# One-hot construction and accumulate order on the vector engine in `add_up`, with the matching tensor-engine wait

A Trainium2 kernel in raw Bass, reviewed for correctness before it was run.

## The reference

~~~python
import numpy as np
import jax
import jax.numpy as jnp
def _softmax(x, axis=-1):
    return jax.nn.softmax(x, axis=axis)
def _gelu(x):
    return jax.nn.gelu(x, approximate=True)
def _silu(x):
    return jax.nn.silu(x)
def _sigmoid(x):
    return jax.nn.sigmoid(x)
def _layernorm(x, axis=-1, eps=1e-05):
    m = jnp.mean(x, axis=axis, keepdims=True)
    v = jnp.var(x, axis=axis, keepdims=True)
    return (x - m) / jnp.sqrt(v + eps)
def _scatter_add(tgt, idx, src, axis=0):
    return tgt.at[idx].add(src)
def _segment_sum(src, seg, n):
    return jax.ops.segment_sum(src, seg, n)
kernel_name = 'mk_gnn_preln_d2_gnn_r8_2cf044'
def setup_inputs(seed: int=0):
    np.random.seed(seed)
    _w = jnp.asarray
    def _rec_inputs():
        import jax
        import jax.numpy as jnp
        _gk = jax.random.key(seed)
        x = -0.0003713 + 1 * jax.random.normal(jax.random.fold_in(_gk, 1), (12500, 128), jnp.float32)
        src = jax.random.randint(jax.random.fold_in(_gk, 2), (200000,), 0, 12500, jnp.int32)
        dst = jnp.minimum((12500 * jax.random.uniform(jax.random.fold_in(_gk, 3), (200000,)) ** 2.0).astype(jnp.int32), 99999)
        _o = jnp.argsort(dst, stable=True)
        src = src[_o]
        dst = dst[_o]
        edge_attr_64 = 0.000149146 + 1.0001 * jax.random.normal(jax.random.fold_in(_gk, 11), (200000, 64), jnp.float32)
        edge_weight = jax.random.uniform(jax.random.fold_in(_gk, 13), (200000,), jnp.float32, 0.0, 999.998)
        node_vec = jax.random.uniform(jax.random.fold_in(_gk, 14), (12500,), jnp.float32, 0.0, 999.994)
        return (x, src, dst, edge_attr_64, edge_weight, node_vec)
    x, src, dst, edge_attr_64, edge_weight, node_vec = _rec_inputs()
    def _L0_gnn_setup():
        import jax, jax.numpy as jnp
        import numpy as np
        N = 12500
        E = 80000
        IN_CH = 128
        OUT_CH = 128
        MSG_DIM = 64
        TIME_DIM = 64
        EDGE_DIM = MSG_DIM + TIME_DIM
        HEADS = 4
        def _linear_params(key, fan_in, fan_out, bias=True, scale=0.02):
            k1, k2 = jax.random.split(key)
            W = jax.random.normal(k1, (fan_in, fan_out), jnp.float32) * scale
            if bias:
                b = jax.random.normal(k2, (fan_out,), jnp.float32) * scale
                return (W, b)
            return W
        def transformer_conv(x, src, dst, edge_attr, Wq, bq, Wk, bk, Wv, bv, We, Wskip, bskip):
            n = x.shape[0]
            HC = Wq.shape[1]
            C = HC // HEADS
            q = (x @ Wq + bq).reshape(n, HEADS, C)
            k = (x @ Wk + bk).reshape(n, HEADS, C)
            v = (x @ Wv + bv).reshape(n, HEADS, C)
            e = (edge_attr @ We).reshape(-1, HEADS, C)
            k_j = k[src] + e
            v_j = v[src] + e
            alpha = jnp.einsum('ehc,ehc->eh', q[dst], k_j) / jnp.sqrt(jnp.float32(C))
            amax = jax.ops.segment_max(alpha, dst, num_segments=n)
            expa = jnp.exp(alpha - amax[dst])
            denom = jax.ops.segment_sum(expa, dst, num_segments=n)
            attn = expa / (denom[dst] + 1e-16)
            out = jax.ops.segment_sum(attn[:, :, None] * v_j, dst, num_segments=n)
            out = out.reshape(n, HC)
            return out + x @ Wskip + bskip
        key = jax.random.key(seed)
        ks = jax.random.split(key, 16)
        inp = {'x': jax.random.normal(ks[0], (N, IN_CH), jnp.float32), 'last_update': jax.random.uniform(ks[1], (N,), jnp.float32) * 1000.0, 't': jax.random.uniform(ks[2], (E,), jnp.float32) * 1000.0, 'msg': jax.random.normal(ks[3], (E, MSG_DIM), jnp.float32), 'edge_index': jax.random.randint(ks[4], (2, E), 0, N, jnp.int64)}
        inp['Wt'], inp['bt'] = _linear_params(ks[5], 1, TIME_DIM)
        HC1 = HEADS * (IN_CH // 4)
        inp['Wq1'], inp['bq1'] = _linear_params(ks[6], IN_CH, HC1)
        inp['Wk1'], inp['bk1'] = _linear_params(ks[7], IN_CH, HC1)
        inp['Wv1'], inp['bv1'] = _linear_params(ks[8], IN_CH, HC1)
        inp['We1'] = _linear_params(ks[9], EDGE_DIM, HC1, bias=False)
        inp['Wskip1'], inp['bskip1'] = _linear_params(ks[10], IN_CH, HC1)
        HC2 = HEADS * (OUT_CH // 4)
        inp['Wq2'], inp['bq2'] = _linear_params(ks[11], IN_CH, HC2)
        inp['Wk2'], inp['bk2'] = _linear_params(ks[12], IN_CH, HC2)
        inp['Wv2'], inp['bv2'] = _linear_params(ks[13], IN_CH, HC2)
        inp['We2'] = _linear_params(ks[14], EDGE_DIM, HC2, bias=False)
        inp['Wskip2'], inp['bskip2'] = _linear_params(ks[15], IN_CH, HC2)
        return inp
    _L0_gnn_all = _L0_gnn_setup()
    _L0_gnn_in = {k: v for k, v in _L0_gnn_all.items() if k in ('Wt', 'bt', 'Wq1', 'bq1', 'Wk1', 'bk1', 'Wv1', 'bv1', 'We1', 'Wskip1', 'bskip1', 'Wq2', 'bq2', 'Wk2', 'bk2', 'Wv2', 'bv2', 'We2', 'Wskip2', 'bskip2')}
    del _L0_gnn_all
    def _L1_gnn_setup():
        import jax, jax.numpy as jnp
        import numpy as np
        NUM_LAYERS = 3
        HIDDEN = 128
        N_NODES = 6250
        N_EDGES = 75000
        key = jax.random.key(seed)
        ks = jax.random.split(key, 5)
        x = jax.random.normal(ks[0], (N_NODES, HIDDEN), dtype=jnp.float32)
        edge_index = jax.random.randint(ks[1], (2, N_EDGES), 0, N_NODES, dtype=jnp.int32)
        scale = 1.0 / np.sqrt(HIDDEN)
        Wl = jax.random.uniform(ks[2], (NUM_LAYERS, HIDDEN, HIDDEN), jnp.float32, -scale, scale)
        bl = jnp.zeros((NUM_LAYERS, HIDDEN), dtype=jnp.float32)
        Wr = jax.random.uniform(ks[3], (NUM_LAYERS, HIDDEN, HIDDEN), jnp.float32, -scale, scale)
        return {'x': x, 'edge_index': edge_index, 'Wl': Wl, 'bl': bl, 'Wr': Wr}
    _L1_gnn_all = _L1_gnn_setup()
    _L1_gnn_in = {k: v for k, v in _L1_gnn_all.items() if k in ('Wl', 'bl', 'Wr')}
    del _L1_gnn_all
    return {'x': x, 'src': src, 'dst': dst, 'edge_attr_64': edge_attr_64, 'edge_weight': edge_weight, 'node_vec': node_vec, 'L0_gnn_Wt': _L0_gnn_in['Wt'], 'L0_gnn_bt': _L0_gnn_in['bt'], 'L0_gnn_Wq1': _L0_gnn_in['Wq1'], 'L0_gnn_bq1': _L0_gnn_in['bq1'], 'L0_gnn_Wk1': _L0_gnn_in['Wk1'], 'L0_gnn_bk1': _L0_gnn_in['bk1'], 'L0_gnn_Wv1': _L0_gnn_in['Wv1'], 'L0_gnn_bv1': _L0_gnn_in['bv1'], 'L0_gnn_We1': _L0_gnn_in['We1'], 'L0_gnn_Wskip1': _L0_gnn_in['Wskip1'], 'L0_gnn_bskip1': _L0_gnn_in['bskip1'], 'L0_gnn_Wq2': _L0_gnn_in['Wq2'], 'L0_gnn_bq2': _L0_gnn_in['bq2'], 'L0_gnn_Wk2': _L0_gnn_in['Wk2'], 'L0_gnn_bk2': _L0_gnn_in['bk2'], 'L0_gnn_Wv2': _L0_gnn_in['Wv2'], 'L0_gnn_bv2': _L0_gnn_in['bv2'], 'L0_gnn_We2': _L0_gnn_in['We2'], 'L0_gnn_Wskip2': _L0_gnn_in['Wskip2'], 'L0_gnn_bskip2': _L0_gnn_in['bskip2'], 'L1_gnn_Wl': _L1_gnn_in['Wl'], 'L1_gnn_bl': _L1_gnn_in['bl'], 'L1_gnn_Wr': _L1_gnn_in['Wr']}
def reference(x, src, dst, edge_attr_64, edge_weight, node_vec, L0_gnn_Wt, L0_gnn_bt, L0_gnn_Wq1, L0_gnn_bq1, L0_gnn_Wk1, L0_gnn_bk1, L0_gnn_Wv1, L0_gnn_bv1, L0_gnn_We1, L0_gnn_Wskip1, L0_gnn_bskip1, L0_gnn_Wq2, L0_gnn_bq2, L0_gnn_Wk2, L0_gnn_bk2, L0_gnn_Wv2, L0_gnn_bv2, L0_gnn_We2, L0_gnn_Wskip2, L0_gnn_bskip2, L1_gnn_Wl, L1_gnn_bl, L1_gnn_Wr):
    import jax
    import jax.numpy as jnp
    def _L0_gnn_ref(x, last_update, t, msg, edge_index, Wt, bt, Wq1, bq1, Wk1, bk1, Wv1, bv1, We1, Wskip1, bskip1, Wq2, bq2, Wk2, bk2, Wv2, bv2, We2, Wskip2, bskip2):
        import jax, jax.numpy as jnp
        import numpy as np
        N = 12500
        E = 80000
        IN_CH = 128
        OUT_CH = 128
        MSG_DIM = 64
        TIME_DIM = 64
        EDGE_DIM = MSG_DIM + TIME_DIM
        HEADS = 4
        def _linear_params(key, fan_in, fan_out, bias=True, scale=0.02):
            k1, k2 = jax.random.split(key)
            W = jax.random.normal(k1, (fan_in, fan_out), jnp.float32) * scale
            if bias:
                b = jax.random.normal(k2, (fan_out,), jnp.float32) * scale
                return (W, b)
            return W
        def transformer_conv(x, src, dst, edge_attr, Wq, bq, Wk, bk, Wv, bv, We, Wskip, bskip):
            n = x.shape[0]
            HC = Wq.shape[1]
            C = HC // HEADS
            q = (x @ Wq + bq).reshape(n, HEADS, C)
            k = (x @ Wk + bk).reshape(n, HEADS, C)
            v = (x @ Wv + bv).reshape(n, HEADS, C)
            e = (edge_attr @ We).reshape(-1, HEADS, C)
            k_j = k[src] + e
            v_j = v[src] + e
            alpha = jnp.einsum('ehc,ehc->eh', q[dst], k_j) / jnp.sqrt(jnp.float32(C))
            amax = jax.ops.segment_max(alpha, dst, num_segments=n)
            expa = jnp.exp(alpha - amax[dst])
            denom = jax.ops.segment_sum(expa, dst, num_segments=n)
            attn = expa / (denom[dst] + 1e-16)
            out = jax.ops.segment_sum(attn[:, :, None] * v_j, dst, num_segments=n)
            out = out.reshape(n, HC)
            return out + x @ Wskip + bskip
        src, dst = (edge_index[0], edge_index[1])
        rel_t = last_update[src] - t
        rel_t_enc = jnp.cos(rel_t[:, None] * Wt[0][None, :] + bt)
        edge_attr = jnp.concatenate([rel_t_enc, msg], axis=-1)
        h = transformer_conv(x, src, dst, edge_attr, Wq1, bq1, Wk1, bk1, Wv1, bv1, We1, Wskip1, bskip1)
        return transformer_conv(h, src, dst, edge_attr, Wq2, bq2, Wk2, bk2, Wv2, bv2, We2, Wskip2, bskip2)
    def _L1_gnn_ref(x, edge_index, Wl, bl, Wr):
        import jax, jax.numpy as jnp
        import numpy as np
        NUM_LAYERS = 3
        HIDDEN = 128
        N_NODES = 6250
        N_EDGES = 75000
        src = edge_index[0]
        dst = edge_index[1]
        n = x.shape[0]
        deg = jax.ops.segment_sum(jnp.ones(src.shape[0], dtype=x.dtype), dst, num_segments=n)
        inv_deg = (1.0 / jnp.maximum(deg, 1.0))[:, None]
        h = x
        for i in range(NUM_LAYERS):
            agg = jax.ops.segment_sum(h[src], dst, num_segments=n) * inv_deg
            h = agg @ Wl[i].T + bl[i] + h @ Wr[i].T
            if i < NUM_LAYERS - 1:
                h = jax.nn.relu(h)
        return h
    edge_index = jnp.stack([src, dst])
    h = jnp.maximum(_layernorm(x, axis=-1), 0.0)
    x = x + _L0_gnn_ref(h, node_vec, edge_weight, edge_attr_64, edge_index, L0_gnn_Wt, L0_gnn_bt, L0_gnn_Wq1, L0_gnn_bq1, L0_gnn_Wk1, L0_gnn_bk1, L0_gnn_Wv1, L0_gnn_bv1, L0_gnn_We1, L0_gnn_Wskip1, L0_gnn_bskip1, L0_gnn_Wq2, L0_gnn_bq2, L0_gnn_Wk2, L0_gnn_bk2, L0_gnn_Wv2, L0_gnn_bv2, L0_gnn_We2, L0_gnn_Wskip2, L0_gnn_bskip2)
    h = jnp.maximum(_layernorm(x, axis=-1), 0.0)
    x = x + _L1_gnn_ref(h, edge_index, L1_gnn_Wl, L1_gnn_bl, L1_gnn_Wr)
    return x
_drawn_inputs = setup_inputs
def setup_inputs(seed=0):
    import zlib
    import numpy as np
    out = dict(_drawn_inputs(seed))
    spreads = {'L1_gnn_bl': (0.0, 0.1)}
    factors = {'L0_gnn_bt': 64.0,
     'L0_gnn_Wq1': 8.0,
     'L0_gnn_bq1': 64.0,
     'L0_gnn_Wk1': 8.0,
     'L0_gnn_bk1': 64.0,
     'L0_gnn_bv1': 8.0,
     'L0_gnn_bskip1': 8.0,
     'L0_gnn_Wq2': 37.357,
     'L0_gnn_bq2': 64.0,
     'L0_gnn_Wk2': 42.146,
     'L0_gnn_bk2': 64.0,
     'L0_gnn_bv2': 2.781,
     'L0_gnn_bskip2': 3.132}
    for name, (base, spread) in spreads.items():
        noise = np.random.default_rng([zlib.crc32(name.encode()), seed]).standard_normal(out[name].shape)
        drawn = base * np.exp(spread * noise) if base else spread * noise
        out[name] = jnp.asarray(drawn.astype(out[name].dtype))
    for name, factor in factors.items():
        out[name] = (out[name] * factor).astype(out[name].dtype)
    return out
~~~

## The kernel before

This version passed the check below.

Parts that the change does not touch are left out, as marked.

~~~python
from contextlib import ExitStack, contextmanager
import concourse.bass as bass
from concourse import mybir
F32 = mybir.dt.float32
BF16 = mybir.dt.bfloat16
I32 = mybir.dt.int32
ALU = mybir.AluOpType
ACT = mybir.ActivationFunctionType
AX = mybir.AxisListType
D = 128
HEADS = 4
C = D // HEADS
MSG = 64
EP = 128
NP = 125
GR = 4
NG = 16
UNROLL = 8
RING = 4
PR = 4
KVW = 2 * D + 4
ACW = D + HEADS
BIG = 1.0e30
ROUND = 12582912.0
TWO_PI = 6.283185
INV_TWO_PI = 0.15915494309189535
class Shapes:
    def __init__(self, x, src):
# ... lines 29 to 34 left out
        self.G = self.I // GR
        assert self.N % NP == 0 and self.NB % 4 == 0 and self.NQ <= 128
class Store:
    pass
class Chain:
    def __init__(self, engine, sem):
        self.engine, self.sem, self.n = engine, sem, 0
    def link(self, instruction):
        self.n += 1
        instruction.then_inc(self.sem, 1)
        self.engine.wait_ge(self.sem, self.n)
def at_least(engine, sem, value):
    if not isinstance(value, int) or value > 0:
        engine.wait_ge(sem, value)
def reached(n, back=0):
    return not isinstance(n, int) or n - back >= 0
def pipeline(engine, count, lag, step):
    for n in range(UNROLL):
# ... lines 53 to 61 left out
def phase(nc, k):
    made = []
    def sem(name):
        made.append(nc.alloc_semaphore(name=k.tag + name))
# ... lines 66 to 70 left out
def constants(nc, k):
    with phase(nc, k) as (c, sem):
# ... lines 73 to 85 left out
        def _(dve):
            dve.wait_ge(made, 4)
            dve.tensor_copy(k.ident_b[:, :], k.ident[:, :])
            dve.tensor_copy(k.node_iota[:, :], k.node_iota_i[:, :]).then_inc(cast, 1)
            dve.wait_ge(cast, 1)
            dve.tensor_copy(k.node_iota_b[:, :], k.node_iota[:, :]).then_inc(cast, 1)
            dve.wait_ge(cast, 2)
def item_tables(nc, k, s, a):
    NQ, T, I = s.NQ, s.T, s.I
    SL = NG * EP
    with phase(nc, k) as (c, sem):
        def sb(name, shape, dt=F32):
            return c.enter_context(nc.sbuf_tensor(k.tag + name, shape, dt))
# ... lines 99 to 116 left out
        dst_f = sb("dst_f", [128, NG, EP])
        local = sb("local", [128, NG, EP])
        valid = sb("valid", [128, NG, EP])
        ps_row = c.enter_context(nc.psum_tensor("ps_row", [128, 4, 512], F32))
        ps_t = [c.enter_context(nc.psum_tensor(k.tag + f"ps_t{i}", [128, 4, 128], F32)) for i in range(2)]
# ... lines 122 to 138 left out
        def _(pool):
# ... lines 140 to 143 left out
            for g in range(NG):
                for table, out, done in ((a.dst, dst_q, dst_in), (a.src, src_q, src_in), (a.weight, weight_q, weight_in)):
                    pool.indirect_dma_start(out[0:NQ, g, :], None, table,
                                            bass.IndirectOffsetOnAxis(ap=tile_of_i[0:NQ, g:g + 1], axis=0)).then_inc(done, 16)
        @block.vector
        def _(dve):
# ... lines 150 to 159 left out
            for g in range(NG):
                last = dve.tensor_scalar(junk[0:NQ, :], leave_all[0:NQ, :], item_f[0:NQ, g:g + 1], 0.0,
                                         ALU.is_lt, ALU.add, accum_out=tile_of[0:NQ, g:g + 1])
                ch.link(last)
            ch.link(dve.tensor_scalar(tile_of[0:NQ, :], tile_of[0:NQ, :], float(T - 1), None, ALU.min))
            ch.link(dve.tensor_tensor(block_of[0:NQ, :], item_f[0:NQ, :], tile_of[0:NQ, :], ALU.subtract))
            ch.link(dve.tensor_scalar(block_of[0:NQ, :], block_of[0:NQ, :], float(s.NB), None, ALU.min))
            dve.tensor_copy(tile_of_i[0:NQ, :], tile_of[0:NQ, :])
            dve.tensor_copy(block_of_i[0:NQ, :], block_of[0:NQ, :]).then_inc(tiles_known, 1)
            ch.link(dve.tensor_scalar(base[0:NQ, :], block_of[0:NQ, :], float(NP), None, ALU.mult))
            dve.wait_ge(dst_in, 16 * NG)
            ch.link(dve.tensor_copy(dst_f[0:NQ, :, :], dst_q[0:NQ, :, :]))
            ch.link(dve.tensor_tensor(local[0:NQ, :, :], dst_f[0:NQ, :, :],
                                      base[0:NQ, :].unsqueeze(2).broadcast_to([NQ, NG, EP]), ALU.subtract))
            dve.wait_ge(src_in, 16 * NG)
            dve.tensor_copy(src_f[0:NQ, :, :], src_q[0:NQ, :, :])
            ch.link(dve.tensor_scalar(valid[0:NQ, :, :], local[0:NQ, :, :], 0.0, None, ALU.is_ge))
            ch.link(dve.scalar_tensor_tensor(valid[0:NQ, :, :], local[0:NQ, :, :], float(NP), valid[0:NQ, :, :],
                                             ALU.is_lt, ALU.mult))
            ch.link(dve.scalar_tensor_tensor(local[0:NQ, :, :], local[0:NQ, :, :], 1.0, valid[0:NQ, :, :],
                                             ALU.add, ALU.mult))
            dve.tensor_scalar(local[0:NQ, :, :], local[0:NQ, :, :], -1.0, None, ALU.add).then_inc(local_done, 1)
            ch.link(dve.scalar_tensor_tensor(dst_f[0:NQ, :, :], dst_f[0:NQ, :, :], 1.0, valid[0:NQ, :, :],
                                             ALU.add, ALU.mult))
            ch.link(dve.tensor_scalar(k.key[0:NQ, :], dst_f[0:NQ, :, :].rearrange("q g e -> q (g e)"), -1.0, None, ALU.add))
            dve.wait_ge(placed, NG // 4)
            ch.link(dve.tensor_copy(k.local_b[:, :], k.local[:, :]))
        order = [(t, g4) for t in range(3) for g4 in range(NG // 4)]
        @block.tensor
        def _(pe):
# ... lines 190 to 196 left out
            for j, (t, g4) in enumerate(order):
                table = (local, src_f, weight_q)[t]
                at_least(pe, placed, j - 1)
                for g in range(4):
                    last = pe.transpose(ps_t[j % 2][:, g, 0:NQ], table[0:NQ, 4 * g4 + g, :], k.ident[0:NQ, 0:NQ])
                last.then_inc(turned, 1)
        @block.scalar
        def _(act):
# ... lines 205 to 209 left out
            for j, (t, g4) in enumerate(order):
                table = (k.local, k.src, k.weight)[t]
                act.wait_ge(turned, j + 1)
                act.copy(table[:, 0:I].rearrange("p (q g) -> p g q", g=NG)[:, 4 * g4:4 * g4 + 4, :],
                         ps_t[j % 2][:, :, 0:NQ]).then_inc(placed, 1)
            act.wait_ge(placed, len(order))
def layer_norm(nc, k, s):
    NB = s.NB
    with phase(nc, k) as (c, sem):
        def sb(name, shape, dt=F32):
            return c.enter_context(nc.sbuf_tensor(k.tag + name, shape, dt))
# ... lines 221 to 248 left out
        def _(act):
# ... lines 250 to 252 left out
            with act.Fori(0, NB // 2) as it:
                for u in range(2):
                    b = it * 2 + u
                    row = k.nodes[0:NP, bass.ds(b, 1), 0:D].rearrange("p a d -> p (a d)")
                    act.activation(row, row, ACT.Relu, bias=shift[0:NP, bass.ds(b, 1)],
                                   scale=rstd[0:NP, bass.ds(b, 1)]).then_inc(applied, 1)
            act.wait_ge(applied, NB)
def load_nodes(nc, k, s, a):
    with phase(nc, k) as (c, sem):
        vec_rows = c.enter_context(nc.sbuf_tensor("vec_rows", [128, NP], F32))
        ps = c.enter_context(nc.psum_tensor("ps_vec", [128, 128], F32))
# ... lines 264 to 271 left out
        def _(pe):
            pe.wait_ge(vec_in, 16)
            pe.transpose(ps[0:NP, 0:s.NB], vec_rows[0:s.NB, :], k.ident[0:s.NB, 0:s.NB]).then_inc(turned, 1)
        @block.vector
        def _(dve):
            dve.wait_ge(turned, 1)
            dve.tensor_copy(k.vec[0:NP, :], ps[0:NP, 0:s.NB]).then_inc(copied, 1)
            dve.wait_ge(copied, 1)
def project_nodes(nc, k, s, w):
    NB = s.NB
    with phase(nc, k) as (c, sem):
        def sb(name, shape, dt=F32):
            return c.enter_context(nc.sbuf_tensor(k.tag + name, shape, dt))
# ... lines 285 to 290 left out
        ps_t = [c.enter_context(nc.psum_tensor(k.tag + f"pr_ps_t{i}", [128, 512], F32)) for i in range(PR)]
        ps_p = [c.enter_context(nc.psum_tensor(k.tag + f"pr_ps_p{i}", [128, 512], F32)) for i in range(PR)]
        loaded, stilled, turned, copied, projected, added, vec_put, zeroed = map(
            sem, ["pr_loaded", "pr_stilled", "pr_turned_s", "pr_copied", "pr_projected", "pr_added", "pr_vec_put", "pr_zeroed"])
        kv_out = [sem(f"pr_kv_out{i}") for i in range(PR)]
        skip_out = [sem(f"pr_skip_out{i}") for i in range(PR)]
        block = c.enter_context(nc.Block())
        def steps(engine, step):
            for b in range(2 * PR):
                step(b, b % PR)
            with engine.Fori(2, NB // PR) as it:
                for u in range(PR):
                    step(it * PR + u, u)
        def live(b):
            return not isinstance(b, int) or b < NB
        @block.sync
        def _(sp):
            for i in range(4):
                sp.dma_start(weights[:, D * i:D * i + D], w.weights[i]).then_inc(loaded, 16)
                sp.dma_start(bias[:, D * i:D * i + D], w.biases[i].rearrange("(o d) -> o d", o=1).broadcast_to([128, D])).then_inc(loaded, 16)
            def step(b, u):
                sp.wait_ge(added, b + 1)
                sp.wait_ge(vec_put, b + 1)
                sp.dma_start(k.d_kv.rearrange("(b p) d -> p b d", p=NP)[:, bass.ds(b, 1), :].rearrange("p a d -> p (a d)"),
# ... lines 315 to 322 left out
        def _(pe):
            pe.wait_ge(loaded, 128)
            def step(b, u):
                if live(b):
                    pe.wait_ge(stilled, b + 1)
                    if reached(b, PR):
# ... lines 329 to 331 left out
                if reached(b, 1):
                    m, v = b - 1, (u - 1) % PR
                    pe.wait_ge(copied, m + 1)
                    if reached(m, PR):
                        pe.wait_ge(added, m - PR + 1)
                    pe.matmul(ps_p[v][0:NP, :], turned_sb[:, v, :], weights[:, :], start=True, stop=True).then_inc(projected, 1)
            steps(pe, step)
# ... lines 339 to 359 left out
        def _(dve):
# ... lines 361 to 364 left out
            def step(b, u):
# ... lines 366 to 371 left out
                dve.tensor_tensor(skip[0:NP, u, :], ps_p[u][0:NP, 3 * D:4 * D], bias[0:NP, 3 * D:4 * D],
                                  ALU.add).then_inc(added, 1)
            steps(dve, step)
def edge_scores(nc, k, s, a, w, first):
    NGR = s.G
    lag = 3 if first else 2
    with phase(nc, k) as (c, sem):
        def sb(name, shape, dt=F32):
            return c.enter_context(nc.sbuf_tensor(k.tag + name, shape, dt))
        def psums(name, shape, dt=F32):
            return [c.enter_context(nc.psum_tensor(k.tag + f"{name}{i}", shape, dt)) for i in range(2)]
# ... lines 383 to 390 left out
        idx = sb("es_idx", [128, UNROLL, GR], I32)
        onehot = sb("es_onehot", [128, 2, GR, 128], BF16)
        onehot_t = sb("es_onehot_t", [128, RING, GR, EP])
        key_e = sb("es_key", [128, 2, GR, D])
# ... lines 395 to 409 left out
        gathered = [sem(f"es_gathered{i}") for i in range(UNROLL)]
        onehot_made, onehot_turned, onehot_copied = sem("es_oh_made"), sem("es_oh_turned"), sem("es_oh_copied")
        turns_ready = sem("es_turns_ready")
        rel_made, product_made, arg_made = sem("es_rel_made"), sem("es_product_made"), sem("es_arg_made")
# ... lines 414 to 421 left out
        block = c.enter_context(nc.Block())
        def live(n):
            return not isinstance(n, int) or n < NGR
        def ended(n, back):
            return reached(n, back) and live(n - back)
        @block.gpsimd
        def _(pool):
            def step(n, u):
# ... lines 430 to 433 left out
                for i in range(GR):
                    pool.indirect_dma_start(kv[:, u, i, :], None, k.d_kv,
                                            bass.IndirectOffsetOnAxis(ap=idx[:, u, i:i + 1], axis=0)).then_inc(gathered[u], 16)
            pipeline(pool, NGR, 0, step)
        @block.sync
        def _(sp):
            sp.dma_start(we[:, :], w.edge).then_inc(loaded, 16)
            if first:
                sp.dma_start(wt[:, :], a.wt.broadcast_to([128, MSG])).then_inc(loaded, 16)
                sp.dma_start(bt[:, :], a.bt.rearrange("(o d) -> o d", o=1).broadcast_to([128, MSG])).then_inc(loaded, 16)
            def step(n, u):
                if live(n):
                    v = u % RING
                    if first:
# ... lines 448 to 475 left out
        def _(dve):
            dve.wait_ge(loaded, 48 if first else 16)
            if first:
                dve.tensor_scalar(wt[:, :], wt[:, :], INV_TWO_PI, None, ALU.mult).then_inc(turns_ready, 1)
                dve.tensor_scalar(bt[:, :], bt[:, :], INV_TWO_PI, 0.25, ALU.mult, ALU.add).then_inc(turns_ready, 1)
                dve.wait_ge(turns_ready, 2)
            def step(n, u):
                h = u % 2
                if live(n):
                    if reached(n, 2):
                        dve.wait_ge(onehot_turned, n - 1)
                    dve.tensor_tensor(onehot[:, h, :, 0:NP], k.node_iota_b[:, :].unsqueeze(1).broadcast_to([128, GR, NP]),
                                      k.local_b[:, bass.ds(n * GR, GR)].unsqueeze(2).broadcast_to([128, GR, NP]),
                                      ALU.is_equal).then_inc(onehot_made, 1)
                    if first:
                        dve.wait_ge(gathered[u], uses(n, u, UNROLL, 16 * GR))
# ... lines 492 to 496 left out
                r, o = n - 1, 1 - h
                score, reduce = ended(n, lag), first and ended(n, 1)
                if score:
                    if not first:
                        dve.wait_ge(gathered[v], uses(m, v, UNROLL, 16 * GR))
                    dve.wait_ge(e_done, m + 1)
# ... lines 503 to 513 left out
                if score:
                    dve.wait_ge(q_done, m + 1)
                    dve.wait_ge(key_made, m + 1)
                    dve.tensor_tensor(prod[:, g, :, :], key_e[:, g, :, :], ps_q[g][:, :, :], ALU.mult).then_inc(prod_made, 1)
                if first and live(n):
                    dve.wait_ge(product_made, n + 1)
                    if reached(n, 2):
                        dve.wait_ge(code_made, n - 1)
                    dve.tensor_tensor(arg[:, h, :, :], part[:, h, :, :],
                                      bt[:, :].unsqueeze(1).broadcast_to([128, GR, MSG]), ALU.add).then_inc(arg_made, 1)
                if score:
                    dve.wait_ge(prod_made, m + 1)
# ... lines 526 to 530 left out
        def _(act):
# ... lines 532 to 534 left out
            def step(n, u):
                h = u % 2
                if first and ended(n, 2):
                    m, v, g = n - 2, (u - 2) % RING, h
                    act.wait_ge(attr_turned, m + 1)
# ... lines 540 to 542 left out
                    act.copy(attr_t[:, v, :, :], ps_at[g][:, :, :]).then_inc(attr_copied, 1)
                if first and live(n):
                    act.wait_ge(rel_made, n + 1)
                    if reached(n, 2):
# ... lines 547 to 549 left out
                    last.then_inc(product_made, 1)
                if live(n):
                    act.wait_ge(onehot_turned, n + 1)
                    if reached(n, RING):
                        act.wait_ge(q_done, n - RING + 1)
                    act.copy(onehot_t[0:NP, u % RING, :, :], ps_oh[h][0:NP, :, 0:EP]).then_inc(onehot_copied, 1)
                if first and ended(n, 1):
                    m, v, g = n - 1, (u - 1) % RING, 1 - h
                    act.wait_ge(angle_made, m + 1)
                    if reached(m, RING):
                        act.wait_ge(attr_turned, m - RING + 1)
                    act.activation(attr[:, v, :, 0:MSG], arg[:, g, :, :], ACT.Sin, bias=k.zero[:, :], scale=TWO_PI).then_inc(code_made, 1)
                if live(n):
                    act.wait_ge(gathered[u], uses(n, u, UNROLL, 16 * GR))
                    act.copy(idx[:, u, :], k.src[:, bass.ds((n + UNROLL) * GR, GR)]).then_inc(idx_put, 1)
            pipeline(act, NGR, 2 if first else 0, step)
        @block.tensor
        def _(pe):
            pe.wait_ge(loaded, 48 if first else 16)
            def step(n, u):
                h = u % 2
                if live(n):
                    pe.wait_ge(onehot_made, n + 1)
                    if reached(n, 2):
                        pe.wait_ge(onehot_copied, n - 1)
                    for i in range(GR):
                        last = pe.transpose(ps_oh[h][0:NP, i, 0:EP], onehot[:, h, i, 0:NP], k.ident_b[:, :])
                    last.then_inc(onehot_turned, 1)
                if ended(n, lag - 1):
# ... lines 579 to 588 left out
                    last.then_inc(e_done, 1)
                    _, blocks = nc.values_load_multi_w_load_instructions(
                        k.block_row[0:1, bass.ds(m * GR, GR)], engines=[mybir.EngineType.PE], min_val=0, max_val=s.NB,
                        skip_runtime_bounds_check_because="item_tables holds the blocks in 0 .. NB")
                    pe.wait_ge(onehot_copied, m + 1)
                    if reached(m, 2):
                        pe.wait_ge(prod_made, m - 1)
                    for i in range(GR):
                        last = pe.matmul(ps_q[g][:, i, :], onehot_t[0:NP, v, i, :],
                                         k.query[0:NP, bass.ds(blocks[i], 1), 0:D].rearrange("p a d -> p (a d)"),
                                         start=True, stop=True)
                    last.then_inc(q_done, 1)
                if first and ended(n, 1):
                    m, v, g = n - 1, (u - 1) % RING, 1 - h
                    pe.wait_ge(message_in[v], uses(m, v, RING, 16 * GR))
# ... lines 604 to 610 left out
def softmax_weights(nc, k, s):
    NQ, SL = s.NQ, NG * EP
    with phase(nc, k) as (c, sem):
        def sb(name, shape, dt=F32):
            return c.enter_context(nc.sbuf_tensor(k.tag + name, shape, dt))
# ... lines 616 to 625 left out
        ps_f = [c.enter_context(nc.psum_tensor(k.tag + f"sm_ps_f{i}", [128, HEADS, 128], F32)) for i in range(2)]
        ps_r = [c.enter_context(nc.psum_tensor(k.tag + f"sm_ps_r{i}", [128, 4, 128], F32)) for i in range(3)]
# ... lines 628 to 632 left out
        def _(pe):
            for g in range(NG):
                at_least(pe, put, g - 1)
                for h in range(HEADS):
                    v = k.score[:, :].rearrange("p (q g h) -> p g h q", g=NG, h=HEADS)[:, g, h, :]
# ... lines 638 to 645 left out
            for g in range(NG):
                at_least(pe, back, g - 1)
                for h in range(HEADS):
                    last = pe.transpose(ps_f[g % 2][:, h, 0:NQ], peak[0:NQ, h, EP * g:EP * g + EP], k.ident[0:NQ, 0:NQ])
# ... lines 650 to 664 left out
        def _(dve):
# ... lines 666 to 669 left out
            ch.link(dve.scalar_tensor_tensor(cut[0:NQ, 1:SL], k.key[0:NQ, 1:SL], 0.0, k.key[0:NQ, 0:SL - 1],
                                             ALU.add, ALU.not_equal))
            ch.link(dve.tensor_scalar(cut[0:NQ, 1:SL], cut[0:NQ, 1:SL], -BIG, None, ALU.mult))
            dve.wait_ge(put, NG)
            for h in range(HEADS):
# ... lines 675 to 683 left out
            ch.link(last)
            dve.tensor_tensor(diag[0:NQ, :, 0:NQ], edge[0:NQ, :].unsqueeze(2).broadcast_to([NQ, 10, NQ]),
                              k.ident[0:NQ, 0:NQ].unsqueeze(1).broadcast_to([NQ, 10, NQ]), ALU.mult).then_inc(seam, 1)
            for end in range(2):
                slot = (0, SL - 1)[end]
# ... lines 689 to 709 left out
def add_up(nc, k, s, weighted):
    NGR = s.G
    W = ACW if weighted else D + 1
    ring = RING if weighted else UNROLL
    with phase(nc, k) as (c, sem):
        def sb(name, shape, dt=F32):
            return c.enter_context(nc.sbuf_tensor(k.tag + name, shape, dt))
        rows = sb("au_rows", [128, ring, GR, ACW])
        onehot = sb("au_onehot", [128, 2, GR, 128])
        if weighted:
            value = sb("au_value", [128, ring, GR, D])
        else:
            idx = sb("au_idx", [128, UNROLL, GR], I32)
        ps = [[c.enter_context(nc.psum_tensor(k.tag + f"au_ps{i}{j}", [128, 2, 256], F32)) for j in range(2)] for i in range(4)]
        arrived = [sem(f"au_arrived{i}") for i in range(ring)]
        ones_put, zeroed, idx_put, gather_turn = sem("au_ones_put"), sem("au_zeroed"), sem("au_idx_put"), sem("au_gather_turn")
        onehot_made, scaled, weight_put = sem("au_onehot_made"), sem("au_scaled"), sem("au_weight_put")
        summed, added = sem("au_summed"), sem("au_added")
        block = c.enter_context(nc.Block())
        def live(n):
            return not isinstance(n, int) or n < NGR
        @block.sync
        def _(sp):
            if weighted:
                def step(n, u):
                    if reached(n, ring):
                        sp.wait_ge(scaled, n - ring + 1)
                    sp.dma_start(value[:, u % ring, :, :].rearrange("p a d -> p (a d)"),
                                 k.d_value[bass.ds(n, 1), :, :].rearrange("a p d -> (a p) d")).then_inc(arrived[u % ring], 16)
                pipeline(sp, NGR, 0, step)
        @block.gpsimd
        def _(pool):
            if not weighted:
                pool.memset(rows[:, :, :, D:ACW], 1.0).then_inc(ones_put, 1)
            def step(n, u):
                if weighted:
                    pool.wait_ge(arrived[u % ring], uses(n, u, ring, 16))
                    if reached(n, ring):
                        pool.wait_ge(summed, n - ring + 1)
                    pool.tensor_tensor(rows[:, u % ring, :, 0:D].rearrange("p i (h c) -> p i h c", c=C),
                                       value[:, u % ring, :, :].rearrange("p i (h c) -> p i h c", c=C),
                                       k.score[:, bass.ds(n * (GR * HEADS), GR * HEADS)].rearrange("p (i h) -> p i h", h=HEADS)
                                       .unsqueeze(3).broadcast_to([128, GR, HEADS, C]), ALU.mult).then_inc(scaled, 1)
                else:
                    pool.wait_ge(idx_put, n + 1)
                    if reached(n, ring):
                        pool.wait_ge(summed, n - ring + 1)
                    pool.sem_inc(gather_turn, 1)
                    for i in range(GR):
                        pool.indirect_dma_start(rows[:, u, i, 0:D], None, k.d_node,
                                                bass.IndirectOffsetOnAxis(ap=idx[:, u, i:i + 1], axis=0)).then_inc(arrived[u], 16)
            pipeline(pool, NGR, 0, step)
        @block.scalar
        def _(act):
            half = (s.NB + 1) * ACW // 2
            if weighted:
                for big in (k.big1, k.big2):
                    act.activation(big[:, half:2 * half], k.zero[:, 0:1].broadcast_to([128, half]), ACT.Copy).then_inc(zeroed, 1)
                def step(n, u):
                    if reached(n, ring):
                        act.wait_ge(summed, n - ring + 1)
                    act.copy(rows[:, u % ring, :, D:ACW],
                             k.score[:, bass.ds(n * (GR * HEADS), GR * HEADS)].rearrange("p (i h) -> p i h", h=HEADS)).then_inc(weight_put, 1)
                pipeline(act, NGR, 0, step)
            else:
                act.copy(idx[:, :, :], k.src[:, 0:UNROLL * GR].rearrange("p (r i) -> p r i", i=GR)).then_inc(idx_put, UNROLL)
                act.activation(k.big_acc(weighted)[:, half:2 * half], k.zero[:, 0:1].broadcast_to([128, half]), ACT.Copy).then_inc(zeroed, 1)
                def step(n, u):
                    act.wait_ge(arrived[u], uses(n, u, ring, 16 * GR))
                    act.copy(idx[:, u, :], k.src[:, bass.ds((n + UNROLL) * GR, GR)]).then_inc(idx_put, 1)
                pipeline(act, NGR, 0, step)
        @block.vector
        def _(dve):
            half = (s.NB + 1) * ACW // 2
            dve.memset(k.big_acc(weighted)[:, 0:half], 0.0).then_inc(zeroed, 1)
            if weighted:
                dve.memset(k.big1[:, 0:half], 0.0).then_inc(zeroed, 1)
            accs = (k.nodes, k.query) if weighted else (k.acc(weighted),)
            dve.wait_ge(zeroed, 2 * len(accs))
            def step(n, u):
                blocks = None
                if reached(n, 2):
                    m, g = n - 2, (u - 2) % 4
                    _, blocks = nc.values_load_multi_w_load_instructions(
                        k.block_row[0:1, bass.ds(m * GR, GR)], engines=[mybir.EngineType.DVE], min_val=0, max_val=s.NB,
                        skip_runtime_bounds_check_because="item_tables holds the blocks in 0 .. NB")
                    dve.wait_ge(summed, m + 1)
                def add(i):
                    row = accs[i % len(accs)][0:NP, bass.ds(blocks[i], 1), 0:W].rearrange("p a d -> p (a d)")
                    at_least(dve, added, m * GR + i + 1 - len(accs))
                    dve.tensor_tensor(row, row, ps[g][i // 2][0:NP, i % 2, 0:W], ALU.add).then_inc(added, 1)
                for i in range(GR):
                    if blocks is not None:
                        add(i)
                    if live(n):
                        if i == 0 and reached(n, 2):
                            dve.wait_ge(summed, n - 1)
                        dve.tensor_scalar(onehot[:, u % 2, i, 0:NP], k.node_iota[:, :], k.local[:, bass.ds(n * GR + i, 1)],
                                          None, ALU.is_equal).then_inc(onehot_made, 1)
            pipeline(dve, NGR, 2, step)
            dve.wait_ge(added, NGR * GR)
        @block.tensor
        def _(pe):
            if not weighted:
                pe.wait_ge(ones_put, 1)
            def step(n, u):
                pe.wait_ge(onehot_made, (n + 1) * GR)
                if weighted:
                    pe.wait_ge(scaled, n + 1)
                    pe.wait_ge(weight_put, n + 1)
                else:
                    pe.wait_ge(arrived[u], uses(n, u, ring, 16 * GR))
                if reached(n, 4):
                    pe.wait_ge(added, (n - 3) * GR)
                for i in range(GR):
                    last = pe.matmul(ps[u % 4][i // 2][0:NP, i % 2, 0:W], onehot[:, u % 2, i, 0:NP], rows[:, u % ring, i, 0:W],
                                     start=True, stop=True)
                last.then_inc(summed, 1)
            pipeline(pe, NGR, 0, step)
def finish_conv(nc, k, s, a, residual):
    NB = s.NB
    with phase(nc, k) as (c, sem):
        def sb(name, shape, dt=F32):
            return c.enter_context(nc.sbuf_tensor(k.tag + name, shape, dt))
        share = sb("fc_share", [128, NB, HEADS])
        skip = sb("fc_skip", [128, 4, D])
        x = sb("fc_x", [128, 4, D])
        norm = sb("fc_norm", [128, 2, D])
        own, normed, out_made, x_made, final = map(sem, ["fc_own", "fc_normed", "fc_out", "fc_xm", "fc_final"])
        skip_in = [sem(f"fc_skip_in{i}") for i in range(4)]
        x_in = [sem(f"fc_x_in{i}") for i in range(4)]
        stored = sem("fc_stored")
        block = c.enter_context(nc.Block())
        def steps(engine, step):
            for b in range(4):
                step(b, b)
            if NB > 4:
                with engine.Fori(1, NB // 4) as it:
                    for u in range(4):
                        step(it * 4 + u, u)
        def uses(b, u):
            return (b // 4 + 1) * 16 if isinstance(b, int) else (b - u + 4) * 4
        @block.sync
        def _(sp):
            def step(b, u):
                if reached(b, 4):
                    sp.wait_ge(final, b - 3)
                sp.dma_start(skip[0:NP, u, :], k.d_skip[bass.ds(b * NP, NP), :]).then_inc(skip_in[u], 16)
                if residual:
                    sp.dma_start(x[0:NP, u, :], a.x[bass.ds(b * NP, NP), :]).then_inc(x_in[u], 16)
            steps(sp, step)
            if residual:
                sp.wait_ge(final, NB)
                sp.dma_start(k.d_x1.rearrange("(b p) d -> p b d", p=NP), k.nodes[0:NP, 0:NB, 0:D]).then_inc(stored, 16)
                sp.wait_ge(stored, 16)
        @block.vector
        def _(dve):
            ch = Chain(dve, own)
            ch.link(dve.tensor_tensor(k.nodes[0:NP, 0:NB, :], k.nodes[0:NP, 0:NB, :], k.query[0:NP, 0:NB, :], ALU.add))
            ch.link(dve.tensor_scalar(share[0:NP, :, :], k.nodes[0:NP, 0:NB, D:ACW], 1e-16, None, ALU.add))
            ch.link(dve.reciprocal(share[0:NP, :, :], share[0:NP, :, :]))
            def step(b, u):
                row = k.nodes[0:NP, bass.ds(b, 1), 0:D].rearrange("p a d -> p (a d)")
                dve.tensor_tensor(norm[0:NP, u % 2, :].rearrange("p (h c) -> p h c", c=C),
                                  row.rearrange("p (h c) -> p h c", c=C),
                                  share[0:NP, bass.ds(b, 1), :].rearrange("p a h -> p (a h)").unsqueeze(2).broadcast_to([NP, HEADS, C]),
                                  ALU.mult).then_inc(normed, 1)
                if residual:
                    dve.wait_ge(x_in[u], uses(b, u))
                    dve.wait_ge(skip_in[u], uses(b, u))
                    dve.tensor_tensor(skip[0:NP, u, :], skip[0:NP, u, :], x[0:NP, u, :], ALU.add).then_inc(x_made, 1)
                    dve.wait_ge(x_made, b + 1)
                dve.wait_ge(skip_in[u], uses(b, u))
                dve.wait_ge(normed, b + 1)
                dve.tensor_tensor(row, norm[0:NP, u % 2, :], skip[0:NP, u, :], ALU.add).then_inc(final, 1)
            steps(dve, step)
            dve.wait_ge(final, NB)
# ... lines 887 to 894 left out
def finish_mean_layer(nc, k, s, a, layer, layers, out):
    NB = s.NB
    last_layer = layer == layers - 1
    with phase(nc, k) as (c, sem):
        def sb(name, shape, dt=F32):
            return c.enter_context(nc.sbuf_tensor(k.tag + name, shape, dt))
# ... lines 901 to 910 left out
        ps_t = [c.enter_context(nc.psum_tensor(k.tag + f"fm_ps_t{i}", [128, 2, 128], F32)) for i in range(PR)]
        ps_o = [c.enter_context(nc.psum_tensor(k.tag + f"fm_ps_o{i}", [128, D], F32)) for i in range(PR)]
# ... lines 913 to 918 left out
        def steps(engine, lag, step):
# ... lines 920 to 924 left out
            for b in range(NB, NB + lag):
                step(b, b % PR)
        def live(b):
            return not isinstance(b, int) or b < NB
        @block.sync
        def _(sp):
            sp.dma_start(wl[:, :], a.wl[layer]).then_inc(loaded, 16)
            sp.dma_start(wr[:, :], a.wr[layer]).then_inc(loaded, 16)
            sp.dma_start(bl[:, :], a.bl[layer:layer + 1, :].broadcast_to([128, D])).then_inc(loaded, 16)
            def step(b, u):
                if live(b) and last_layer:
                    if reached(b, PR):
                        sp.wait_ge(made, b - PR + 1)
# ... lines 938 to 948 left out
        def _(dve):
            ch = Chain(dve, own)
            ch.link(dve.tensor_scalar(inv[0:NP, :], acc[0:NP, 0:NB, D], 1.0, None, ALU.max))
            ch.link(dve.reciprocal(inv[0:NP, :], inv[0:NP, :]))
            dve.wait_ge(loaded, 48)
            def step(b, u):
                if live(b):
                    if reached(b, PR):
                        dve.wait_ge(turned, b - PR + 1)
                    dve.tensor_scalar(mean[0:NP, u, :], acc[0:NP, bass.ds(b, 1), 0:D].rearrange("p a d -> p (a d)"),
                                      inv[0:NP, bass.ds(b, 1)], None, ALU.mult).then_inc(meaned, 1)
                if reached(b, 3):
                    m, v = b - 3, (u - 3) % PR
# ... lines 962 to 973 left out
        def _(pe):
            pe.wait_ge(loaded, 48)
            def step(b, u):
                if live(b):
                    pe.wait_ge(meaned, b + 1)
                    pe.wait_ge(stilled, b + 1)
# ... lines 980 to 1000 left out
        def _(act):
            def step(b, u):
                if live(b):
                    act.wait_ge(turned, b + 1)
                    if reached(b, PR):
                        act.wait_ge(multiplied, b - PR + 1)
                    act.copy(turned_sb[:, u, :, :], ps_t[u][:, :, 0:NP]).then_inc(copied, 1)
                if reached(b, 3) and not last_layer:
                    m, v = b - 3, (u - 3) % PR
                    act.wait_ge(biased, m + 1)
# ... lines 1011 to 1013 left out
def graph_kernel(nc, a, out):
# ... lines 1015 to 1017 left out
    def dram(name, shape, dt=F32):
        return nc.dram_tensor(name, shape, dt, kind="Internal").ap()
# ... lines 1020 to 1027 left out
    with ExitStack() as c:
        def sb(name, shape, dt=F32):
            return c.enter_context(nc.sbuf_tensor(name, shape, dt))
        k.ident = sb("ident", [128, 128])
        k.ident_b = sb("ident_b", [128, 128], BF16)
        k.node_iota_i = sb("node_iota_i", [128, NP], I32)
        k.node_iota = sb("node_iota", [128, NP])
        k.node_iota_b = sb("node_iota_b", [128, NP], BF16)
        k.ones = sb("ones", [128, 128])
# ... lines 1037 to 1039 left out
        k.tile_row, k.block_row = walk[0:1, :], walk[1:2, :]
        k.local = sb("local_t", [128, s.I])
        k.local_b = sb("local_b", [128, s.I], BF16)
        k.src = sb("src_t", [128, s.I + UNROLL * GR], I32)
# ... lines 1044 to 1073 left out
def layout(inputs):
    import numpy as np
    N = inputs["x"].shape[0]
# ... lines 1077 to 1094 left out
def build(nc, arrays):
    def tensor(name):
        v = arrays[name]
        return nc.dram_tensor(f"in_{name}", v.shape, mybir.dt.from_np(v.dtype), kind="ExternalInput").ap()
# ... lines 1099 to 1110 left out
    out = nc.dram_tensor("out_0_dram", arrays["x"].shape, F32, kind="ExternalOutput").ap()
# ... lines 1112 to 1121 left out
~~~

## The change

For each group of four items, `add_up` builds the one-hot selection matrices with a single broadcast `tensor_tensor` compare instead of four `tensor_scalar` compares. The compare is issued at the head of the step, so the tensor engine's next operand is ready before the vector engine turns to the four accumulator adds of the group two trips back. `onehot_made` now counts groups rather than items, and the tensor engine's wait is rescaled to match. The aim is fewer vector instructions per group with the same arithmetic.

~~~diff
--- before.py
+++ after.py
@@ -786,35 +786,32 @@
                 dve.memset(k.big1[:, 0:half], 0.0).then_inc(zeroed, 1)
             accs = (k.nodes, k.query) if weighted else (k.acc(weighted),)
             dve.wait_ge(zeroed, 2 * len(accs))
             def step(n, u):
-                blocks = None
+                if live(n):
+                    if reached(n, 2):
+                        dve.wait_ge(summed, n - 1)
+                    dve.tensor_tensor(onehot[:, u % 2, :, 0:NP], k.node_iota[:, :].unsqueeze(1).broadcast_to([128, GR, NP]),
+                                      k.local[:, bass.ds(n * GR, GR)].unsqueeze(2).broadcast_to([128, GR, NP]),
+                                      ALU.is_equal).then_inc(onehot_made, 1)
                 if reached(n, 2):
                     m, g = n - 2, (u - 2) % 4
                     _, blocks = nc.values_load_multi_w_load_instructions(
                         k.block_row[0:1, bass.ds(m * GR, GR)], engines=[mybir.EngineType.DVE], min_val=0, max_val=s.NB,
                         skip_runtime_bounds_check_because="item_tables holds the blocks in 0 .. NB")
                     dve.wait_ge(summed, m + 1)
-                def add(i):
-                    row = accs[i % len(accs)][0:NP, bass.ds(blocks[i], 1), 0:W].rearrange("p a d -> p (a d)")
-                    at_least(dve, added, m * GR + i + 1 - len(accs))
-                    dve.tensor_tensor(row, row, ps[g][i // 2][0:NP, i % 2, 0:W], ALU.add).then_inc(added, 1)
-                for i in range(GR):
-                    if blocks is not None:
-                        add(i)
-                    if live(n):
-                        if i == 0 and reached(n, 2):
-                            dve.wait_ge(summed, n - 1)
-                        dve.tensor_scalar(onehot[:, u % 2, i, 0:NP], k.node_iota[:, :], k.local[:, bass.ds(n * GR + i, 1)],
-                                          None, ALU.is_equal).then_inc(onehot_made, 1)
+                    for i in range(GR):
+                        row = accs[i % len(accs)][0:NP, bass.ds(blocks[i], 1), 0:W].rearrange("p a d -> p (a d)")
+                        at_least(dve, added, m * GR + i + 1 - len(accs))
+                        dve.tensor_tensor(row, row, ps[g][i // 2][0:NP, i % 2, 0:W], ALU.add).then_inc(added, 1)
             pipeline(dve, NGR, 2, step)
             dve.wait_ge(added, NGR * GR)
         @block.tensor
         def _(pe):
             if not weighted:
                 pe.wait_ge(ones_put, 1)
             def step(n, u):
-                pe.wait_ge(onehot_made, (n + 1) * GR)
+                pe.wait_ge(onehot_made, n + 1)
                 if weighted:
                     pe.wait_ge(scaled, n + 1)
                     pe.wait_ge(weight_put, n + 1)
                 else:
~~~

## The check

The check is the build for the chip, then a run in the instruction-level simulator with its race detector on. The run must end, and the outputs must be finite and agree with the reference within bounds. The ways it can end:

A. it passes
B. a data race: two accesses to the same memory (SBUF, PSUM or DRAM) that nothing orders, a PSUM bank conflict among them
C. a semaphore race: a wait that different increments can meet, or an increment or clear that is not ordered with a wait and can change what the wait sees
D. deadlock or hang: instructions wait on each other for ever, whether the build finds the cycle, the simulator stops, or the run times out
E. NaN or inf turns up in an output or on the way
F. wrong values: finite, but they differ from the reference by more than the check allows
G. a read of memory that was never written or still holds another tile's data, or an access out of bounds
H. the build refuses the kernel: no space, an operand or instruction that the hardware rules do not allow, or a check of the builder such as low-precision accumulation
I. the chip stops the program with an error

## The review, before the run

**`onehot_made` counts.** The old code made four increments per trip against a wait of `(n + 1) * GR`. The new code makes one increment per trip, on the single compare, against `pe.wait_ge(onehot_made, n + 1)`. `add_up` is shown in full and only the tensor engine waits on this semaphore. The two drain trips (lag 2) fail `live(n)`, so they make no increment, and the tensor engine, with lag 0, runs no trip for them. The counts match.

**`onehot` reuse.** There are two slots, chosen by `u % 2`. Trip n overwrites what trip n-2's matmuls read. `dve.wait_ge(summed, n - 1)` precedes the compare, and `summed` is incremented on the last matmul of each trip. The value n-1 therefore means that trips 0 to n-2 are complete. For n = 0 and 1 the wait is rightly skipped.

**PSUM ring.** `ps[u % 4]` is two tensors of [128, 2, 256] fp32, 2 KiB per partition each. All eight banks are used, two per group.
- Adds of trip m read after `dve.wait_ge(summed, m + 1)`.
- Matmuls of trip n write after `added >= (n - 3) * GR`, which means trips up to n-4 are drained.
- The tensor engine and the vector engine are never in one bank together.
- The two matmuls that share a bank both use `start=True` on disjoint columns. Clearing the written-bits is harmless because nothing accumulates there.

**Deadlock from the new order.** Compare n needs matmuls n-2. Those need compare n-2 and the adds through trip n-6, which the vector engine issues in step n-4. Matmuls n need the adds of trip n-4, issued in step n-2. Every dependence points to an earlier vector step, so moving the compare ahead of the adds closes no cycle. In the drain steps the adds still run because `reached(n, 2)` is outside `live(n)`. `added` ends at NGR * GR, as the final wait expects.

**Accumulator read-modify-write.** This deserves the least trust, because the adds are now back to back with no compare between them. The ordering never relied on the compares.
- With two accumulators, add number j = m*4 + i waits for `added >= j - 1`, so add j-2, the last on the same buffer, has finished. Add j-1 uses the other buffer.
- Across trips, i = 0 waits for m*4 - 1, which covers i = 2 of the previous trip. The parity holds because GR is even.
- With one accumulator the wait is j, so every earlier add is complete.
- The Trainium skill's VectorE page warns that the pipeline drain does not make a same-engine read-after-write safe. Here a semaphore does the ordering.

**Semaphore ordering.** `added` and `onehot_made` are incremented only by the vector engine, in program order. No second source can satisfy a wait early.

**Shapes and operand rules.** The output is [128, 4, 125] with a row pitch of 128. `node_iota` is [128, 125], broadcast over the group. `k.local[:, bass.ds(n * GR, GR)]` is [128, 4], broadcast over 125. `edge_scores` already uses the same form with a dynamic slice on the bf16 copies. The largest column is 4*G - 1 = I - 1, in bounds. Both SBUF inputs start at partition 0, so the skill's different-quadrant hazard for VectorE does not apply. A compare with two SBUF inputs can make GpSimd reads wait in the weighted form, but that costs only time.

**Uninitialised reads.** The matmul reads only columns 0:NP of `onehot`, and all four rows are written before the increment. `k.local` and `block_row` come from an earlier phase.

**Numerics.** Small integers are compared exactly in fp32, and invalid edges hold -1, which matches no node. The values and the add order are the same as before.

**Python scoping.** `blocks`, `m` and `g` are set and used within one branch, so dropping the `None` sentinel leaves no unbound use.

Chances: A 94%, B 2%, C 1%, D 1%, E 0.3%, F 0.7%, G 0.3%, H 0.6%, I 0.1%.

Forecast: A

## The result

The version passed the check.

## Which parts matter

Each of these was run through the same check:

- the change without its part at lines 790 to 790 (from `blocks = None`) of the kernel before: deadlocked ("DeadlockException: Deadlock detected! / simulate(): machine quiescent with 10 timeline(s) still parked — deadlock: /   core 0 I-16664: parked on SemWait { wait: SyncWait { sync_type: semaphore, id: 109, ant_name: Some("conv0_au_scaled"), wait_mode: sem_ge_reg, wait_value: None, wait_reg: Some("SP_tmp_4501") }, receive_overhead_ns: 0 }")
- the change without its part at lines 816 to 816 (from `pe.wait_ge(onehot_made, (n + 1) * GR)`) of the kernel before: deadlocked ("DeadlockException: Deadlock detected! / simulate(): machine quiescent with 11 timeline(s) still parked — deadlock: /   core 0 I-17044: parked on SemWait { wait: SyncWait { sync_type: semaphore, id: 109, ant_name: Some("conv0_au_scaled"), wait_mode: sem_ge_reg, wait_value: None, wait_reg: Some("SP_tmp_4501") }, receive_overhead_ns: 0 }")

## Why

Every changed wait still has exactly the increments it needs, and no vector-engine wait depends on something later in that engine's own stream. The pass supports both statements; the two runs with a part left out test the first.

**Increments of `onehot_made` against the tensor engine's wait.** Each live trip issues one compare ending in `.then_inc(onehot_made, 1)`. The tensor engine waits with `pe.wait_ge(onehot_made, n + 1)`.

With the old `(n + 1) * GR` kept, the run deadlocked. In code order:
- The vector engine makes compares 0 and 1 without a `summed` wait, so the semaphore stands at 2.
- At step 2 its next instruction in line is `dve.wait_ge(summed, n - 1)`, which asks for 1.
- The tensor engine's trip 0 is the holder of that increment. It stands earlier, at its `onehot_made` wait, asking for 4.
- Neither can move.

GpSimd scales trips 0 to 3 and at trip 4 waits for `summed` to reach 1. That leaves `scaled` at 4. The sync engine's trips 0 to 7 need at most 4 and trip 8 needs 5. This agrees with the reported wait on `conv0_au_scaled` with a register value. That waiter is downstream of the cycle and is not its origin.

**The compare itself.** The part at `blocks = None` is where the new compare enters. Without it, the old loop and its compares are also gone, so nothing increments `onehot_made`. The tensor engine stops at trip 0 asking for 1, and the vector engine stops at step 2 at `dve.wait_ge(summed, m + 1)`. GpSimd and the sync engine stop as before. The same `scaled` wait was reported.

**Reuse of the two `onehot` slots.** Trip n overwrites what the matmuls of trip n-2 read. `dve.wait_ge(summed, n - 1)` means that trips 0 to n-2 have finished. A wait for n-2 would leave the matmuls of trip n-2 unordered against the overwrite (not run). A wait for n + 1 would ask for the matmuls of trip n, which need the compare behind that wait, and would deadlock (not run).

**The compare ahead of the adds.** Compare n depends on matmuls n-2. Those need compare n-2 and, through `pe.wait_ge(added, (n - 3) * GR)`, the adds up to trip n-6. The vector engine issues those adds in step n-4. Everything needed lies earlier in its stream.

**PSUM reuse.** The adds of trip m follow `dve.wait_ge(summed, m + 1)`. Matmuls write a bank pair again only after the adds of four trips earlier. In the two drain steps the compare and its wait are absent, so `summed, m + 1` is the only guard there. It sits outside `live(n)`, so it still runs.

**Adjacent accumulator adds.** The compares no longer stand between adds. `at_least(dve, added, m * GR + i + 1 - len(accs))` orders each add after the previous one on the same accumulator: add j waits for j-1 adds with two accumulators, and for j with one. Allowing one more add in flight would leave two read-modify-writes of one buffer unordered when the blocks coincide (not run).

**Values.** The compare takes the same fp32 integers, and the adds keep their order. The full version passed, so the three-dimensional broadcast forms with a dynamic slice are accepted by the build and give values within the check's bounds.

The evidence does not settle whether the new order is faster, since no time is shown. It also does not explain why one failing run parked 10 timelines and the other 11. No run removes the `added` waits, or a `summed` wait by itself, so their necessity rests on the code.

## On a chip

The pass says nothing of speed. By the Trainium skill's VectorE and SBUF pages an fp32 `tensor_scalar` in SBUF can run at 2×, in a two-port mode that itself contends with GpSimd, while `tensor_tensor` runs at 1× and its two SBUF inputs contend with GpSimd reads, so fewer instructions need not mean less time. No chip run is shown.

## The review in hindsight

The forecast was right, and the step that decided it was the count: "The new code makes one increment per trip, on the single compare, against `pe.wait_ge(onehot_made, n + 1)`." Both runs with a part left out broke exactly that balance, one by removing the increments and one by keeping the old scale.

The deadlock paragraph was also sound. "Every dependence points to an earlier vector step" holds when compare n, matmuls n-2 and adds n-6 are laid out in order, and the review did lay them out.

It gave least trust to the adjacent accumulator adds and closed that with the `added` arithmetic for one and two accumulators. No run tests that place by removing its wait, so the pass agrees with the argument without isolating it.

No real flaw affects the forecast. The review did not note that for live trips `dve.wait_ge(summed, m + 1)` repeats the wait already made before the compare (the version before had the same pair in the other order), and that it is the sole guard only in the drain steps.

## What to carry to other kernels

When several instructions are merged into one, recount every semaphore they raised and, where the total raised changes, rescale each wait on it in the same change. Here the old scale of four against one increment per trip stopped the tensor engine at trip 0, and the rest behind it. When the deadlock report names a semaphore, follow the chain back from that waiter: the first parked waiter printed here waited on `scaled`, while the missing counts were on `onehot_made`. When work is moved ahead in one engine's stream, follow its wait through the other engines and check that whatever it needs from that same stream is issued earlier there.
